# A change to a kernel

A Trainium2 kernel in raw Bass. Each change is traced through the code before it is run; then its result is given, and at the end why.

## The inputs

The reference program's inputs, by name, type and shape:

~~~text
x: float32 [64, 128, 256]
ctx_1024: float32 [64, 128, 256]
L0_attn_Wq: float32 [256, 1024]
L0_attn_bq: float32 [1024]
L0_attn_Wk: float32 [256, 1024]
L0_attn_Wv: float32 [256, 1024]
L0_attn_Wproj: float32 [1024, 256]
L0_attn_bproj: float32 [256]
L0_attn_Wr: float32 [256, 160]
L0_attn_br: float32 [160]
L0_attn_b_nd: float32 [10, 256]
L0_xattn_Wq: float32 [256, 256]
L0_xattn_Wk: float32 [256, 256]
L0_xattn_Wv: float32 [256, 256]
L0_xattn_Wo: float32 [256, 256]
L0_ffn_w_gate: float32 [8, 256]
L0_ffn_w_fc: float32 [8, 128, 256]
L0_ffn_w_proj: float32 [8, 256, 128]
~~~

## The kernel

This version passes the check below. Parts that the changes do not touch are left out, as marked.

~~~python
from contextlib import ExitStack
import concourse.bass as bass
from concourse import mybir
F32 = mybir.dt.float32
F32R = mybir.dt.float32r
U32 = mybir.dt.uint32
ALU = mybir.AluOpType
ACT = mybir.ActivationFunctionType
P = 128
BIG = 1.0e9
EPS = 1e-5
FILL = [
    ([("VX", 0, -1), ("Q", 1, 0)], [("K", 1, 0)]),
    ([("V", 1, 0)], [("WO", 0, -2)]),
    ([("Q", 2, 0)], [("K", 2, 0), ("LN2", 0, -2)]),
    ([("X2T", 0, -2), ("V", 2, 0)], [("Q", 3, 0)]),
    ([("K", 3, 0), ("RT", 0, -2)], [("V", 3, 0)]),
    ([("GATE", 0, -2)], [("XS", 0, 1), ("GT", 0, -2)]),
    ([("R", 0, 1), ("R", 1, 1)], [("C", 0, 1), ("C", 1, 1), ("R", 2, 1)]),
    ([("C", 2, 1), ("C", 3, 1), ("R", 3, 1)], [("C", 4, 1), ("C", 5, 1)]),
    ([("C", 6, 1), ("C", 7, 1)], [("X1C", 0, -1)]),
    ([("CS", 0, 0), ("WP", 0, 0)], []),
    ([("FC", 0, -2), ("FC", 1, -2)], [("FC", 2, -2), ("FC", 3, -2), ("LN1", 0, 0)]),
    ([("GB", 0, -2)], [("X1T", 0, 0), ("GB", 1, -2)]),
    ([("MO", 0, -2)], [("Q", 0, 1)]),
    ([("GB", 2, -2), ("MO", 1, -2)], [("K", 0, 1)]),
    ([("GB", 3, -2), ("MO", 2, -2)], [("V", 0, 1), ("MO", 3, -2)]),
    ([("QX", 0, 0)], [("LN3", 0, -2), ("KX", 0, 0)]),
]
SLOTS = len(FILL)
BANKED = {"Q": 4, "K": 4, "V": 4, "R": 4, "C": 8, "WP": 1, "X1T": 1, "QX": 1, "KX": 1, "VX": 1,
          "WO": 1, "X2T": 1, "RT": 1, "GT": 1, "FC": 4, "GB": 4}
BANK_ORDER = [it for a, b in FILL for it in a + b if it[0] in BANKED]
BANK = {(w, n): j % 2 for j, (w, n, _) in enumerate(BANK_ORDER)}
def decoder_kernel(nc, x, x_t, ctx_t, wq, bq, wk, wv, wproj, bproj, wr, br, b_rev,
                   xwq_t, xwk_t, xwv_t, xwo_t, wg_t, wfc_t, wpj_t, consts, out):
    B, T, E = x.shape
    NG = B // 2
    HD = wq.shape[1]
    H = 16
    DQ = HD // H
    NB = b_rev.shape[0]
    NE, I = wfc_t.shape[1], wfc_t.shape[2]
    XD = E // H
    KC = E // P
    N2 = 2 * T
    RW = 4 * NB
    R3 = 3 * RW
    ROW = 4 * T + T
    assert T == P and E == 2 * P and DQ == 64 and XD == 16 and I == P and NE == 8 and R3 <= P
    scratch = nc.dram_tensor("bias_scratch", [8, T * ROW], F32, kind="Internal").ap()
    with ExitStack() as es:
        def sb(name, cols, dt=F32, parts=P):
            return es.enter_context(nc.sbuf_tensor(name, [parts, cols], dt))
        def ps(name):
            return es.enter_context(nc.psum_tensor(name, [P, 512], F32))
        def sem(name):
            return es.enter_context(nc.semaphore(name))
        def pair(name, cols):
            return sb(name + "_hi", cols, F32R), sb(name + "_lo", cols, F32R)
# ... lines 61 to 65 left out
        wp_s = sb("wp_s", (HD // P) * E)
# ... lines 67 to 81 left out
        at = sb("at", 8 * N2)
# ... lines 83 to 90 left out
        xn = sb("xn", 2 * E)
# ... lines 92 to 96 left out
        x1 = sb("x1", 2 * E)
        x1_old = sb("x1_old", 2 * E)
        x1_t = pair("x1_t", KC * N2)
        qx = sb("qx", KC * N2)
        kx = [sb(f"kx{j}", KC * N2) for j in range(2)]
        vx = sb("vx", 2 * H * 2 * XD)
        ax = sb("ax", KC * N2)
        x2 = sb("x2", 2 * E)
        x2_t = pair("x2_t", KC * N2)
        logit = sb("logit", 2 * NE)
# ... lines 107 to 110 left out
        gate = sb("gate", 2 * NE)
        gate2 = sb("gate2", 2 * NE)
        g_t = (sb("g_t_hi", N2, F32R, NE), sb("g_t_lo", N2, F32R, NE))
        hg = pair("hg", 2 * N2)
        S = [ps("ps_s0"), ps("ps_s1")]
        TP = [ps("ps_t0"), ps("ps_t1")]
        AV = ps("ps_av")
        FB = [ps("ps_f0"), ps("ps_f1")]
        MOB = ps("ps_mo")
        pe = {w: sem(f"pe_{w}") for w in list(BANKED) + ["MO"]}
        ev = {w: sem(f"ev_{w}") for w in list(BANKED) + ["MO"]}
        scores = {h: sem(f"scores_{h}") for h in "AB"}
        masked = {h: sem(f"masked_{h}") for h in "AB"}
        exped = {h: sem(f"exped_{h}") for h in "AB"}
        inved = {h: sem(f"inved_{h}") for h in "AB"}
        normed = {h: sem(f"normed_{h}") for h in "AB"}
        turned = {h: sem(f"turned_{h}") for h in "AB"}
        prob_out = {h: sem(f"prob_out_{h}") for h in "AB"}
        summed = {h: sem(f"summed_{h}") for h in "AB"}
        av_out = {h: sem(f"av_out_{h}") for h in "AB"}
        x_split, x_split_lo = sem("x_split"), sem("x_split_lo")
        c_split, c_split_lo = sem("c_split"), sem("c_split_lo")
# ... lines 133 to 136 left out
        rstd_ready = [sem(f"rstd_ready{n}") for n in (1, 2, 3)]
        ln_done = [sem(f"ln_done{n}") for n in (1, 2, 3)]
        tops_ready, gexp_ready, gate_ready = sem("tops_ready"), sem("gexp_ready"), sem("gate_ready")
        gate_copied = sem("gate_copied")
        h_hi, h_lo = sem("h_hi"), sem("h_lo")
        ld_xt, ld_xn, ld_ct, st_out = sem("ld_xt"), sem("ld_xn"), sem("ld_ct"), sem("st_out")
        bias_w = [sem(f"bias_w{k}") for k in range(8)]
        bias_r = [sem(f"bias_r{k}") for k in range(8)]
# ... lines 145 to 153 left out
        eps_added = [sem(f"eps_added{n}") for n in (1, 2, 3)]
        def live(g):
            return not isinstance(g, int) or 0 <= g < NG
        def need(eng, s, value):
            if not isinstance(value, int) or value > 0:
                eng.wait_ge(s, value)
        def passed(eng, mark):
            eng.sem_inc(mark, 1)
        def heads_at(i, k):
            if k >= SLOTS:
                i, k = i + 1, k - SLOTS
            if k < 0:
                i, k = i - 1, k + SLOTS
            g = i if k < 8 else i - 1
            return ("A" if k < 8 else "B", g, k % 8) if live(g) else None
        def heads_before(i, k, d):
            k -= d
            while True:
                got = heads_at(i, k)
                if got or not isinstance(i, int):
                    return got
                k -= 8
                if 16 * i + k < 0:
                    return None
                while k < 0:
                    i, k = i - 1, k + SLOTS
        def rounds(eng, one_round):
            for i in (-1, 0, 1, 2):
                one_round(i)
            with eng.Fori(3, NG - 1) as i:
                one_round(i)
            for i in (NG - 1, NG, NG + 1):
                one_round(i)
        wq_d = wq.rearrange("(k p) n -> p k n", p=P)
        wk_d = wk.rearrange("(k p) n -> p k n", p=P)
        wv_d = wv.rearrange("(k p) n -> p k n", p=P)
        split_w = [
            (wq_d, wq_s, KC * HD, -1.0 / 8.0),
            (wk_d, wk_s, KC * HD, 1.0),
            (wv_d, wv_s, KC * HD, 1.0),
            (wr, wr_s, KC * 4 * R3, 1.0),
# ... lines 195 to 200 left out
        ]
        stages = [at[:, 0:2048], qkv[:, 0:2048]]
        NW = len(split_w)
        x_g = x.rearrange("(g s) t e -> g t s e", s=2)
        out_g = out.rearrange("(g s) t e -> g t s e", s=2)
        xt_g = x_t.rearrange("(k p) (g n) -> g p k n", p=P, n=N2)
        ct_g = ctx_t.rearrange("(k p) (g n) -> g p k n", p=P, n=N2)
        block = es.enter_context(nc.Block())
        @block.sync
        def _(sp):
            for n, (src, _, cols, _) in enumerate(split_w):
                if n >= 2:
                    sp.wait_ge(w_lo, n - 1)
                if src is wr:
                    for d in range(3):
                        for k in range(KC):
                            dst = stages[n % 2][:, k * 4 * R3:(k + 1) * 4 * R3].rearrange("p (b d n) -> p b d n", b=4, d=3)
                            sp.dma_start(dst[:, :, d, :], wr[k * P:(k + 1) * P, :].rearrange("p (b n) -> p b n", b=4)
                                         ).then_inc(ld_w[n % 2], 16)
                else:
                    dst = stages[n % 2][:, 0:cols]
                    if len(src.shape) == 3:
                        dst = dst.rearrange("p (k n) -> p k n", k=KC)
                    sp.dma_start(dst, src).then_inc(ld_w[n % 2], 16)
                if n == 0:
                    sp.dma_start(const[:, :], consts[:, :]).then_inc(ld_c[19], 16)
                    sp.dma_start(wp_s[:, :].rearrange("p (c n) -> p c n", n=E),
                                 wproj.rearrange("(c p) n -> p c n", p=P)).then_inc(ld_c[0], 16)
                    sp.dma_start(wo_s[:, :].rearrange("p (c n) -> p c n", n=E),
# ... lines 230 to 235 left out
                    for d in range(3):
                        for h in range(4):
                            sp.dma_start(c_s[0][d * RW + h * NB:d * RW + (h + 1) * NB, h * T:(h + 1) * T],
                                         b_rev[:, :]).then_inc(ld_c[7 + 4 * d + h], 16)
                    for k in range(8):
                        sp.dma_start(scratch[k, :].rearrange("(t w) -> t w", w=ROW)[:, 4 * T:ROW],
                                     c_s[1][:, 0:T]).then_inc(pad_w, 16)
            def one_round(i):
                for k in range(SLOTS):
                    if k == 0 and live(i):
                        need(sp, ev["WP"], i)
                        sp.dma_start(xn[:, :].rearrange("p (s e) -> p s e", s=2), x_g[i]).then_inc(ld_xn, 16)
                    if k == 0 and live(i + 1):
                        need(sp, c_split, i)
                        need(sp, c_split_lo, i)
                        sp.dma_start(raw[:, :].rearrange("p (k n) -> p k n", k=KC), xt_g[i + 1]).then_inc(ld_xt, 16)
                    if k == 6 and live(i):
                        need(sp, x_split, i + 2 if live(i + 1) else NG)
                        need(sp, x_split_lo, i + 2 if live(i + 1) else NG)
                        sp.dma_start(raw[:, :].rearrange("p (k n) -> p k n", k=KC), ct_g[i]).then_inc(ld_ct, 16)
                    for what, n, off in FILL[k][0] + FILL[k][1]:
                        if what == "C" and live(i + off):
                            need(sp, ev["C"], 8 * (i + off) + n + 1)
                            passed(sp, sp_passed)
                            need(sp, bias_r[n], 16 * (i + off))
                            if isinstance(i, int) and i + off == 0 and n == 0:
                                sp.wait_ge(pad_w, 128)
                            sp.dma_start(scratch[n, :].rearrange("(t w) -> t w", w=ROW)[:, 0:4 * T],
                                         c_s[n % 2][:, :]).then_inc(bias_w[n], 16)
                    g, m = (i, k + 4) if k < 4 else (i + 1, k - 12)
                    if (k < 4 or k >= 12) and live(g):
                        sp.wait_ge(bias_w[m], 16 * (g + 1))
                        passed(sp, sp_passed)
                        need(sp, masked["A"], 32 * g + 4 * (m - 4) + 4)
                        sp.dma_start(bias[m % 4][:, :],
                                     scratch[m, T - 1:T - 1 + T * (ROW - 1)].rearrange("(t w) -> t w", w=ROW - 1)[:, 0:4 * T]
                                     ).then_inc(bias_r[m], 16)
                    if k == 15 and live(i - 2):
                        need(sp, ln_done[2], i - 1)
                        sp.dma_start(out_g[i - 2], x2[:, :].rearrange("p (s e) -> p s e", s=2)).then_inc(st_out, 16)
            rounds(sp, one_round)
            sp.wait_ge(st_out, 16 * NG)
        @block.tensor
        def _(te):
            te.wait_ge(w_lo, NW)
            te.wait_ge(const_dve, 6)
            te.wait_ge(const_pool, 5)
            te.wait_ge(ld_c[19], 16)
            te.wait_ge(ld_c[0], 16)
            te.wait_ge(ld_c[1], 16)
            users = [None, None]
            def free_bank(i, what, n):
                b = BANK[(what, n)]
                if users[b] is not None:
                    w, m, g = users[b]
                    need(te, ev[w], BANKED[w] * g + m + 1)
                return FB[b]
            def three(out_ap, stationary, moving, first, last):
                nc.tensor.matmul(out_ap, stationary(0), moving(0), start=first, stop=False)
                nc.tensor.matmul(out_ap, stationary(0), moving(1), start=False, stop=False)
                return nc.tensor.matmul(out_ap, stationary(1), moving(0), start=False, stop=last)
            def k3(t, k, n):
                return t[:, k * n:(k + 1) * n]
            def item(i, what, n, off):
                g = i + off
                if not live(g):
                    return
                if what == "MO":
                    te.wait_ge(h_hi, 4 * g + n + 1)
                    te.wait_ge(h_lo, 4 * g + n + 1)
                    if n == 0:
                        need(te, ev["MO"], g)
                    for e in range(2):
                        for s in range(2):
                            for a, b in ((0, 0), (0, 1), (1, 0)):
                                last = nc.tensor.matmul(
                                    MOB[:, s * E:(s + 1) * E], hg[a][:, e * N2 + s * T:e * N2 + (s + 1) * T],
                                    k3(wpj_s[b], 2 * n + e, E), start=(n == 0 and e == 0 and s == 0 and a == 0 and b == 0),
                                    stop=(n == 3 and e == 1 and a == 1), skip_group_check=True)
                    last.then_inc(pe["MO"], 1)
                    return
                if what not in BANKED:
                    return
                F = free_bank(i, what, n)
                if what in "QK":
                    if n == 0:
                        te.wait_ge(x_split_lo, g + 1)
                    w = wq_s if what == "Q" else wk_s
                    for j in range(2):
                        c = 2 * n + j
                        for k in range(KC):
                            last = three(F[:, j * N2:(j + 1) * N2],
                                         lambda a: w[a][:, k * HD + c * P:k * HD + (c + 1) * P],
                                         lambda a: k3(xt[a], k, N2), k == 0, k == KC - 1)
                elif what == "V":
                    for s in range(2):
# ... lines 332 to 335 left out
                elif what == "R":
                    te.wait_ge(x_split_lo, g + 1)
                    for k in range(KC):
                        last = three(F[0:R3, 0:N2],
                                     lambda a: wr_s[a][:, (k * 4 + n) * R3:(k * 4 + n + 1) * R3],
                                     lambda a: k3(xt[a], k, N2), k == 0, k == KC - 1)
                elif what == "C":
                    hb, s = n // 2, n % 2
                    te.wait_ge(ev_rs, 4 * g + hb + 1)
                    last = nc.tensor.matmul(F[:, :], r_st[hb % 2][0:R3, s * T:(s + 1) * T], toep[0:R3, :],
                                            start=True, stop=True)
                elif what == "WP":
                    te.wait_ge(av_out["A"], 8 * g + 8)
                    for s in range(2):
                        for c in range(8):
                            last = nc.tensor.matmul(F[:, s * E:(s + 1) * E], at[:, c * N2 + s * T:c * N2 + (s + 1) * T],
                                                    k3(wp_s, c, E), start=c == 0, stop=c == 7)
                elif what in ("X1T", "X2T"):
                    src, done = (x1, ln_done[0]) if what == "X1T" else (x2, ln_done[1])
                    te.wait_ge(done, g + 1)
                    for k in range(KC):
                        for s in range(2):
                            last = nc.tensor.transpose(F[:, k * N2 + s * T:k * N2 + (s + 1) * T],
                                                       src[:, s * E + k * P:s * E + (k + 1) * P], ident[:, :])
                elif what in ("QX", "KX"):
                    if what == "QX":
                        te.wait_ge(ev["X1T"], g + 1)
                    else:
                        te.wait_ge(c_split_lo, g + 1)
                    w, mov = (xwq_s, x1_t) if what == "QX" else (xwk_s, ct)
                    for c in range(KC):
                        for k in range(KC):
                            last = three(F[:, c * N2:(c + 1) * N2],
                                         lambda a: w[a][:, k * E + c * P:k * E + (c + 1) * P],
                                         lambda a: k3(mov[a], k, N2), k == 0, k == KC - 1)
                elif what == "VX":
                    te.wait_ge(c_split_lo, g + 1)
                    for s in range(2):
                        for k in range(KC):
                            last = three(F[:, s * E:(s + 1) * E],
                                         lambda a: ct[a][:, k * N2 + s * T:k * N2 + (s + 1) * T],
                                         lambda a: k3(xwv_s[a], k, E), k == 0, k == KC - 1)
                elif what == "WO":
                    te.wait_ge(av_out["B"], 8 * g + 8)
                    for s in range(2):
                        for c in range(KC):
                            last = nc.tensor.matmul(F[:, s * E:(s + 1) * E], ax[:, c * N2 + s * T:c * N2 + (s + 1) * T],
                                                    k3(wo_s, c, E), start=c == 0, stop=c == KC - 1)
                elif what == "RT":
                    te.wait_ge(ev["X2T"], g + 1)
                    for s in range(2):
                        for k in range(KC):
# ... lines 388 to 394 left out
                elif what == "GB":
                    te.wait_ge(ev["GT"], g + 1)
                    for e in range(2):
                        nc.tensor.matmul(F[:, e * N2:(e + 1) * N2], one_r[:, 2 * n + e:2 * n + e + 1].to_broadcast([NE, P]), g_t[0][:, :], start=True, stop=False)
                        last = nc.tensor.matmul(F[:, e * N2:(e + 1) * N2], one_r[:, 2 * n + e:2 * n + e + 1].to_broadcast([NE, P]), g_t[1][:, :],
                                                start=False, stop=True)
                elif what == "FC":
                    for e in range(2):
                        for k in range(KC):
                            last = three(F[:, e * N2:(e + 1) * N2],
                                         lambda a: wfc_s[a][:, k * NE * I + (2 * n + e) * I:k * NE * I + (2 * n + e + 1) * I],
                                         lambda a: k3(x2_t[a], k, N2), k == 0, k == KC - 1)
                last.then_inc(pe[what], 1)
                users[BANK[(what, n)]] = (what, n, g)
            def score(i, k):
# ... lines 410 to 420 left out
                else:
                    te.wait_ge(ev["QX"], g + 1)
                    te.wait_ge(ev["KX"], g + 1)
                for h in range(4):
                    if kind == "A":
# ... lines 426 to 433 left out
            def turn(i, k):
                got = heads_at(i, k)
                if got is None:
                    return
                kind, g, m = got
                te.wait_ge(normed[kind], 8 * g + m + 1)
                back = heads_before(i, k, 2)
                if back:
                    need(te, prob_out[back[0]], 8 * back[1] + back[2] + 1)
                for h in range(4):
                    last = nc.tensor.transpose(TP[k % 2][:, h * T:(h + 1) * T], prob[k % 2][:, h * T:(h + 1) * T], ident[:, :])
                last.then_inc(turned[kind], 1)
            def weigh(i, k):
# ... lines 447 to 457 left out
                else:
                    te.wait_ge(ev["VX"], g + 1)
                for h in range(4):
                    rhs = prob_t[k % 2][:, h * T:(h + 1) * T]
# ... lines 462 to 471 left out
            def one_round(i):
                if not isinstance(i, int):
                    for what, n, off in BANK_ORDER[-2:]:
                        users[BANK[(what, n)]] = (what, n, i - 1 + off)
                for k in range(SLOTS):
                    score(i, k + 1)
                    for it in FILL[k][0]:
                        item(i, *it)
                    turn(i, k)
                    for it in FILL[k][1]:
                        item(i, *it)
                    weigh(i, k)
                if not isinstance(i, int):
                    for what, n, off in BANK_ORDER[-2:]:
                        users[BANK[(what, n)]] = (what, n, NG - 2 + off)
            rounds(te, one_round)
        @block.scalar
        def _(act):
            for n, (src, dst, cols, f) in enumerate(split_w):
                act.wait_ge(ld_w[n % 2], 16 * sum(3 * KC if split_w[j][0] is wr else 1 for j in range(n % 2, n + 1, 2)))
                nc.scalar.activation(dst[0][:, 0:cols], stages[n % 2][:, 0:cols], ACT.Copy, scale=f).then_inc(w_hi, 1)
            act.wait_ge(const_dve, 6)
# ... lines 494 to 497 left out
            def item(i, what, n, off):
# ... lines 499 to 501 left out
                F = FB[BANK[(what, n)]] if what in BANKED else None
                if what == "Q":
                    act.wait_ge(pe["Q"], 4 * g + n + 1)
                    need(act, scores["A"], 8 * g + 2 * (n - 2) + 2)
                    for j in range(2):
# ... lines 507 to 510 left out
                elif what == "K":
                    act.wait_ge(pe["K"], 4 * g + n + 1)
                    need(act, scores["A"], 8 * g + 2 * (n - 2) + 2)
                    for j in range(2):
# ... lines 515 to 517 left out
                elif what == "V":
                    act.wait_ge(pe["V"], 4 * g + n + 1)
                    need(act, summed["A"], 8 * g + 2 * (n - 2) + 2)
                    nc.scalar.activation(v_s[:, (n % 2) * 512:(n % 2 + 1) * 512], F[:, :], ACT.Copy).then_inc(ev["V"], 1)
                elif what == "R":
                    act.wait_ge(pe["R"], 4 * g + n + 1)
                    need(act, ev_rs, 4 * g + n)
                    nc.scalar.activation(r_f[0:R3, :], F[0:R3, 0:N2], ACT.Identity,
                                         bias=br_s[0:R3, n:n + 1]).then_inc(ev["R"], 1)
                elif what in ("X1T", "X2T"):
                    t, s, last = (x1_t, x1t_hi, pe["QX"]) if what == "X1T" else (x2_t, x2t_hi, pe["FC"])
                    act.wait_ge(pe[what], g + 1)
                    need(act, last, g if what == "X1T" else 4 * g)
                    nc.scalar.activation(t[0][:, :], F[:, :], ACT.Copy).then_inc(s, 1)
                elif what == "QX":
                    act.wait_ge(pe["QX"], g + 1)
                    need(act, scores["B"], 8 * g)
                    nc.scalar.activation(qx[:, :], F[:, :], ACT.Copy).then_inc(ev["QX"], 1)
                elif what == "GATE":
                    act.wait_ge(tops_ready, g + 1)
                    nc.scalar.activation(gsc[:, 2:4], gsc[:, 0:2], ACT.Exp).then_inc(gexp_ready, 1)
                elif what == "FC":
                    act.wait_ge(pe["FC"], 4 * g + n + 1)
                    need(act, pe["WP"], (i + 1) if live(i) else NG)
                    nc.scalar.activation(at[:, n * 512:(n + 1) * 512], F[:, :], ACT.Gelu).then_inc(ev["FC"], 1)
            def exps(i, k):
                got = heads_at(i, k)
                if got is None:
                    return
                kind, g, m = got
                p = prob[k % 2]
                for h in range(4):
                    act.wait_ge(masked[kind], 32 * g + 4 * m + h + 1)
                    nc.scalar.activation(p[:, h * T:(h + 1) * T], p[:, h * T:(h + 1) * T], ACT.Exp,
                                         bias=low[k % 2][:, h:h + 1], scale=-1.0,
                                         accum_out=total[k % 2][:, h:h + 1]).then_inc(exped[kind], 1)
            def av(i, k):
# ... lines 555 to 560 left out
                if kind == "A":
# ... lines 562 to 564 left out
                    dst = at[:, :].rearrange("p (c s t) -> p c s t", c=8, s=2)[:, 2 * hb:2 * hb + 2, s, :]
                    nc.scalar.activation(dst, AV[:, 0:2 * T].rearrange("p (c t) -> p c t", c=2), ACT.Copy).then_inc(av_out["A"], 1)
                else:
                    if m == 0:
                        need(act, pe["WO"], g)
                    r = 32 * hb
                    dst = ax[r:r + 32, :].rearrange("p (c s t) -> p c s t", c=2, s=2)[:, :, s, :]
                    nc.scalar.activation(dst, AV[r:r + 32, 0:2 * T].rearrange("p (c t) -> p c t", c=2), ACT.Copy).then_inc(av_out["B"], 1)
            def one_round(i):
                for k in range(SLOTS):
                    exps(i, k + 1)
                    for it in FILL[k][0] + FILL[k][1]:
                        item(i, *it)
                    av(i, k)
            rounds(act, one_round)
        @block.vector
        def _(dve):
# ... lines 582 to 601 left out
            dve.wait_ge(pad_w, 128)
            def norm_stats(F, res, g, which, n_sem):
                ch = ln_chain[which]
                nc.vector.tensor_tensor(y[:, :], F, res, ALU.add).then_inc(n_sem, 1)
                dve.wait_ge(n_sem, g + 1)
                for s in range(2):
                    nc.vector.bn_stats(stat[:, 6 * s:6 * s + 6], y[:, s * E:(s + 1) * E]).then_inc(ch, 1)
                dve.wait_ge(ch, 2 * g + 2)
                passed(dve, dve_passed)
                for s in range(2):
                    nc.vector.bn_aggr(mv[:, 2 * s:2 * s + 2], stat[:, 6 * s:6 * s + 6]).then_inc(stats_ready[which], 1)
            def norm_apply(dst, g, which):
                dve.wait_ge(rstd_ready[which], g + 1)
                for s in range(2):
                    last = nc.vector.tensor_scalar(dst[:, s * E:(s + 1) * E], y[:, s * E:(s + 1) * E],
                                                   mv[:, 2 * s:2 * s + 1], rstd[which][:, 2 + s:3 + s], ALU.subtract, ALU.mult)
                last.then_inc(ln_done[which], 1)
            def item(i, what, n, off):
                g = i + off
                if not live(g):
                    return
                F = FB[BANK[(what, n)]] if what in BANKED else None
                if what == "XS":
                    dve.wait_ge(ld_xt, 16 * (g + 1))
                    need(dve, pe["V"], 4 * g)
                    nc.vector.tensor_copy(xt[0][:, :], raw[:, :]).then_inc(x_split, 1)
                elif what == "CS":
                    dve.wait_ge(ld_ct, 16 * (g + 1))
                    need(dve, pe["VX"], g)
                    nc.vector.tensor_copy(ct[0][:, :], raw[:, :]).then_inc(c_split, 1)
                elif what == "R":
                    dve.wait_ge(ev["R"], 4 * g + n + 1)
                    need(dve, pe["C"], 8 * g + 2 * (n - 2) + 2)
                    r = r_st[n % 2][0:R3, :]
                    nc.vector.tensor_scalar(r, r_f[0:R3, :], pick[0:R3, 2:3], None, ALU.mult).then_inc(r_rounded, 1)
# ... lines 637 to 639 left out
                elif what == "C":
                    dve.wait_ge(pe["C"], 8 * g + n + 1)
                    if n >= 2:
                        dve.wait_ge(bias_w[n - 2], 16 * (g + 1))
                    else:
                        need(dve, bias_w[n + 6], 16 * g)
                    nc.vector.tensor_tensor(c_s[n % 2][:, :].rearrange("p (h t) -> p h t", h=4),
                                            F[:, :].rearrange("p (h t) -> p h t", h=4),
                                            cmask[:, :].unsqueeze(1).to_broadcast([P, 4, T]), ALU.add).then_inc(ev["C"], 1)
                elif what == "WP":
                    dve.wait_ge(pe["WP"], g + 1)
                    dve.wait_ge(xn_ready, g + 1)
                    need(dve, ln_done[1], g - 1)
                    need(dve, ev_rs, 4 * (i + 2 if live(i + 1) else NG))
                    norm_stats(F[:, :], xn[:, :], g, 0, ev["WP"])
                elif what == "LN1":
                    need(dve, x1_kept, g)
                    need(dve, pe["X1T"], g)
                    norm_apply(x1, g, 0)
                elif what in ("X1T", "X2T"):
                    t, s = (x1_t, x1t_hi) if what == "X1T" else (x2_t, x2t_hi)
                    dve.wait_ge(s, g + 1)
                    nc.vector.tensor_tensor(t[1][:, :], F[:, :], t[0][:, :].bitcast(F32), ALU.subtract).then_inc(ev[what], 1)
                elif what == "KX":
                    dve.wait_ge(pe["KX"], g + 1)
                    need(dve, scores["B"], 8 * g)
                    for j in range(2):
                        last = nc.vector.tensor_scalar(kx[j][:, :], F[:, :], pick[:, j:j + 1], None, ALU.mult)
                    last.then_inc(ev["KX"], 1)
                elif what == "VX":
                    dve.wait_ge(pe["VX"], g + 1)
                    need(dve, summed["B"], 8 * g)
                    for s in range(2):
                        dst = vx[:, s * 512:(s + 1) * 512].rearrange("p (h a d) -> p h a d", a=4, d=XD)[:, :, 0:4:3, :]
                        last = nc.vector.tensor_copy(dst, F[:, s * E:(s + 1) * E].rearrange("p (h a d) -> p h a d", a=2, d=XD))
                    last.then_inc(ev["VX"], 1)
                elif what == "WO":
                    dve.wait_ge(pe["WO"], g + 1)
                    dve.wait_ge(x1_kept, g + 1)
                    need(dve, ln_done[2], g)
                    norm_stats(F[:, :], x1_old[:, :], g, 1, ev["WO"])
                elif what == "LN2":
                    need(dve, st_out, 16 * g)
                    norm_apply(x2, g, 1)
                elif what == "RT":
                    dve.wait_ge(pe["RT"], g + 1)
                    nc.vector.tensor_copy(logit[:, :], F[:, 0:2 * NE]).then_inc(ev["RT"], 1)
                    dve.wait_ge(ev["RT"], g + 1)
                    passed(dve, dve_passed)
                    for s in range(2):
                        nc.vector.max(top[:, 8 * s:8 * s + 8], logit[:, NE * s:NE * s + NE]).then_inc(rt_chain, 1)
                    dve.wait_ge(rt_chain, 5 * g + 2)
# ... lines 692 to 698 left out
                    nc.vector.tensor_tensor(gsc[:, 0:2].unsqueeze(2), ranked[:, :, 1:2], ranked[:, :, 0:1],
                                            ALU.subtract).then_inc(tops_ready, 1)
                elif what == "GATE":
                    dve.wait_ge(gexp_ready, g + 1)
                    dve.wait_ge(rt_chain, 5 * g + 5)
# ... lines 704 to 709 left out
                    for s in range(2):
                        nc.vector.tensor_scalar(gate2[:, NE * s:NE * s + NE], iota8[:, :], topf[:, 8 * s + 1:8 * s + 2],
                                                gsc[:, 2 + s:3 + s], ALU.is_equal, ALU.mult).then_inc(ga_chain, 1)
                    need(dve, pe["GT"], g)
                    for s in range(2):
                        last = nc.vector.tensor_scalar(gate[:, NE * s:NE * s + NE], iota8[:, :], topf[:, 8 * s:8 * s + 1],
# ... lines 716 to 718 left out
                    nc.vector.tensor_tensor(gate[:, :], gate[:, :], gate2[:, :], ALU.add).then_inc(gate_ready, 1)
                elif what == "GT":
                    dve.wait_ge(pe["GT"], g + 1)
                    need(dve, pe["GB"], 4 * g)
                    nc.vector.tensor_copy(g_t[0][:, :], F[0:NE, 0:N2]).then_inc(gate_copied, 1)
                    dve.wait_ge(gate_copied, g + 1)
                    nc.vector.tensor_tensor(g_t[1][:, :], F[0:NE, 0:N2], g_t[0][:, :].bitcast(F32),
                                            ALU.subtract).then_inc(ev["GT"], 1)
                elif what == "GB":
                    dve.wait_ge(pe["GB"], 4 * g + n + 1)
                    dve.wait_ge(ev["FC"], 4 * g + n + 1)
                    h = at[:, n * 512:(n + 1) * 512]
                    nc.vector.tensor_tensor(h, h, F[:, :], ALU.mult).then_inc(ev["GB"], 1)
                    dve.wait_ge(ev["GB"], 4 * g + n + 1)
                    need(dve, pe["MO"], 4 * g + n)
                    nc.vector.tensor_copy(hg[0][:, :], h).then_inc(h_hi, 1)
                elif what == "LN3":
                    dve.wait_ge(pe["MO"], 4 * g + 4)
                    need(dve, ln_done[0], i + 1 if live(i) else NG)
                    norm_stats(MOB[:, :], x2[:, :], g, 2, ev["MO"])
                    norm_apply(x2, g, 2)
            def mask(i, k):
                got = heads_at(i, k)
                if got is None:
                    return
                kind, g, m = got
                dve.wait_ge(scores[kind], 8 * g + m + 1)
                if kind == "A":
                    dve.wait_ge(bias_r[m], 16 * (g + 1))
                back = heads_before(i, k, 2)
                if back:
                    need(dve, turned[back[0]], 8 * back[1] + back[2] + 1)
                passed(dve, dve_passed)
                for h in range(4):
                    add = bias[m % 4][:, h * T:(h + 1) * T] if kind == "A" else xmask[:, :]
                    nc.vector.tensor_tensor_reduce(prob[k % 2][:, h * T:(h + 1) * T], S[k % 2][:, h * T:(h + 1) * T], add,
                                                   1.0, 3.0e38, ALU.add, ALU.min,
                                                   low[k % 2][:, h:h + 1]).then_inc(masked[kind], 1)
            def invert(i, k):
                got = heads_at(i, k)
                if got is None:
                    return
                kind, g, m = got
                dve.wait_ge(exped[kind], 32 * g + 4 * m + 4)
                nc.vector.reciprocal(inv[k % 2][:, :], total[k % 2][:, :]).then_inc(inved[kind], 1)
            def prob_copy(i, k):
                got = heads_at(i, k)
                if got is None:
                    return
                kind, g, m = got
                dve.wait_ge(turned[kind], 8 * g + m + 1)
                back = heads_before(i, k, 2)
                if back:
                    need(dve, summed[back[0]], 8 * back[1] + back[2] + 1)
                nc.vector.tensor_copy(prob_t[k % 2][:, :], TP[k % 2][:, :]).then_inc(prob_out[kind], 1)
            def one_round(i):
                for k in range(SLOTS):
                    mask(i, k + 1)
                    for it in FILL[k][0]:
                        item(i, *it)
                    prob_copy(i, k)
                    invert(i, k + 1)
                    for it in FILL[k][1]:
                        item(i, *it)
            rounds(dve, one_round)
        @block.gpsimd
        def _(pool):
# ... lines 786 to 793 left out
            def root(g, which):
                pool.wait_ge(stats_ready[which], 2 * g + 2)
                passed(pool, pool_passed)
                r = rstd[which]
                nc.gpsimd.tensor_scalar(r[:, 0:2], mv[:, 1:4:2], EPS, 1.0, ALU.add, ALU.mult).then_inc(eps_added[which], 1)
                pool.wait_ge(eps_added[which], g + 1)
                nc.gpsimd.tensor_tensor(r[:, 2:4], r[:, 0:2], halfpow[:, :], ALU.pow).then_inc(rstd_ready[which], 1)
            def item(i, what, n, off):
                g = i + off
                if not live(g):
                    return
                if what == "XS":
                    pool.wait_ge(x_split, g + 1)
                    nc.gpsimd.tensor_tensor(xt[1][:, :], raw[:, :], xt[0][:, :].bitcast(F32), ALU.subtract).then_inc(x_split_lo, 1)
                elif what == "CS":
                    pool.wait_ge(c_split, g + 1)
                    nc.gpsimd.tensor_tensor(ct[1][:, :], raw[:, :], ct[0][:, :].bitcast(F32), ALU.subtract).then_inc(c_split_lo, 1)
                elif what == "WP":
                    root(g, 0)
                elif what == "WO":
                    root(g, 1)
                elif what == "LN3":
                    root(g, 2)
                elif what == "X1C":
                    pool.wait_ge(ln_done[0], g + 1)
                    need(pool, ev["WO"], g)
                    passed(pool, pool_passed)
                    nc.gpsimd.tensor_scalar(x1_old[:, :], x1[:, :], 1.0, 1.0, ALU.mult, ALU.mult).then_inc(x1_kept, 1)
                elif what == "GB":
                    pool.wait_ge(h_hi, 4 * g + n + 1)
                    nc.gpsimd.tensor_tensor(hg[1][:, :], at[:, n * 512:(n + 1) * 512], hg[0][:, :].bitcast(F32),
                                            ALU.subtract).then_inc(h_lo, 1)
            def normalise(i, k):
                got = heads_at(i, k)
                if got is None:
                    return
                kind, g, m = got
                pool.wait_ge(inved[kind], 8 * g + m + 1)
                p = prob[k % 2][:, :].rearrange("p (h t) -> p h t", h=4)
                nc.gpsimd.tensor_tensor(p, p, inv[k % 2][:, :].unsqueeze(2).to_broadcast([P, 4, T]), ALU.mult).then_inc(normed[kind], 1)
            def one_round(i):
                for k in range(SLOTS):
                    if k == 1 and live(i):
                        pool.wait_ge(ld_xn, 16 * (i + 1))
                        xs = xn[:, :].rearrange("p (s e) -> p s e", s=2)
                        nc.gpsimd.tensor_tensor(xs, xs, bproj_s[:, :].unsqueeze(1).to_broadcast([P, 2, E]), ALU.add).then_inc(xn_ready, 1)
                    for it in FILL[k][0]:
                        item(i, *it)
                    normalise(i, k + 1)
                    for it in FILL[k][1]:
                        item(i, *it)
            rounds(pool, one_round)
def kernel(**inputs):
# ... lines 847 to 850 left out
    B, T, E = a["x"].shape
    NE = a["L0_ffn_w_gate"].shape[0]
# ... lines 853 to 879 left out
    aps = {k: nc.dram_tensor(f"in_{k}", v.shape, mybir.dt.from_np(v.dtype), kind="ExternalInput").ap() for k, v in arrays.items()}
    out = nc.dram_tensor("out", (B, T, E), F32, kind="ExternalOutput").ap()
# ... lines 882 to 885 left out
~~~

## The check

Each version is built for the chip and then run in the instruction-level simulator with its race detector on. The run must end, and the outputs must be finite and agree with the reference within bounds. A version can fail by a data race, a semaphore race, a deadlock, NaN or inf, wrong values, a read of memory that it has not written, or a refusal by the build. The simulator fills memory that was never written with NaN and refuses most reads of bytes that still belong to an earlier tile.

## Change 1, to the kernel above

~~~diff
--- before.py
+++ after.py
@@ -10,25 +10,25 @@
 BIG = 1.0e9
 EPS = 1e-5
 FILL = [
-    ([("VX", 0, -1), ("Q", 1, 0)], [("K", 1, 0)]),
-    ([("V", 1, 0)], [("WO", 0, -2)]),
-    ([("Q", 2, 0)], [("K", 2, 0), ("LN2", 0, -2)]),
-    ([("X2T", 0, -2), ("V", 2, 0)], [("Q", 3, 0)]),
-    ([("K", 3, 0), ("RT", 0, -2)], [("V", 3, 0)]),
-    ([("GATE", 0, -2)], [("XS", 0, 1), ("GT", 0, -2)]),
-    ([("R", 0, 1), ("R", 1, 1)], [("C", 0, 1), ("C", 1, 1), ("R", 2, 1)]),
-    ([("C", 2, 1), ("C", 3, 1), ("R", 3, 1)], [("C", 4, 1), ("C", 5, 1)]),
-    ([("C", 6, 1), ("C", 7, 1)], [("X1C", 0, -1)]),
-    ([("CS", 0, 0), ("WP", 0, 0)], []),
-    ([("FC", 0, -2), ("FC", 1, -2)], [("FC", 2, -2), ("FC", 3, -2), ("LN1", 0, 0)]),
-    ([("GB", 0, -2)], [("X1T", 0, 0), ("GB", 1, -2)]),
-    ([("MO", 0, -2)], [("Q", 0, 1)]),
-    ([("GB", 2, -2), ("MO", 1, -2)], [("K", 0, 1)]),
-    ([("GB", 3, -2), ("MO", 2, -2)], [("V", 0, 1), ("MO", 3, -2)]),
-    ([("QX", 0, 0)], [("LN3", 0, -2), ("KX", 0, 0)]),
+    ([("K", 1, 0), ("LN3", 0, -3)], [("WO", 0, -2)]),
+    ([("Q", 2, 0), ("WON", 0, -2)], [("QX", 0, -1), ("LN2", 0, -2)]),
+    ([("K", 2, 0)], [("V", 2, 0), ("X2T", 0, -2)]),
+    ([("Q", 3, 0)], [("KX", 0, -1), ("RT", 0, -2)]),
+    ([("K", 3, 0)], [("V", 3, 0)]),
+    ([("XS", 0, 1), ("GATE", 0, -2)], [("VX", 0, -1)]),
+    ([("R", 0, 1), ("GT", 0, -2)], [("Q", 0, 1)]),
+    ([("R", 1, 1), ("C", 0, 1), ("X1C", 0, -1)], [("K", 0, 1), ("C", 1, 1)]),
+    ([("CS", 0, 0), ("C", 2, 1), ("WP", 0, 0)], [("R", 2, 1), ("C", 3, 1)]),
+    ([("R", 3, 1), ("C", 4, 1), ("WP", 1, 0)], [("C", 5, 1), ("WPN", 0, 0)]),
+    ([("FC", 0, -2), ("FC", 1, -2), ("LN1", 0, 0)], [("FC", 2, -2), ("FC", 3, -2)]),
+    ([("X1T", 0, 0), ("GB", 0, -2)], [("Q", 1, 1)]),
+    ([("GB", 1, -2), ("MO", 0, -2)], [("V", 0, 1), ("C", 6, 1)]),
+    ([("GB", 2, -2), ("MO", 1, -2)], [("V", 1, 1), ("C", 7, 1)]),
+    ([("GB", 3, -2)], [("MO", 2, -2)]),
+    ([], [("MO", 3, -2), ("MON", 0, -2)]),
 ]
 SLOTS = len(FILL)
-BANKED = {"Q": 4, "K": 4, "V": 4, "R": 4, "C": 8, "WP": 1, "X1T": 1, "QX": 1, "KX": 1, "VX": 1,
+BANKED = {"Q": 4, "K": 4, "V": 4, "R": 4, "C": 8, "X1T": 1, "QX": 1, "KX": 1, "VX": 1,
           "WO": 1, "X2T": 1, "RT": 1, "GT": 1, "FC": 4, "GB": 4}
 BANK_ORDER = [it for a, b in FILL for it in a + b if it[0] in BANKED]
 BANK = {(w, n): j % 2 for j, (w, n, _) in enumerate(BANK_ORDER)}
@@ -117,8 +117,8 @@
         AV = ps("ps_av")
         FB = [ps("ps_f0"), ps("ps_f1")]
         MOB = ps("ps_mo")
-        pe = {w: sem(f"pe_{w}") for w in list(BANKED) + ["MO"]}
-        ev = {w: sem(f"ev_{w}") for w in list(BANKED) + ["MO"]}
+        pe = {w: sem(f"pe_{w}") for w in list(BANKED) + ["WP", "MO"]}
+        ev = {w: sem(f"ev_{w}") for w in list(BANKED) + ["WP", "MO"]}
         scores = {h: sem(f"scores_{h}") for h in "AB"}
         masked = {h: sem(f"masked_{h}") for h in "AB"}
         exped = {h: sem(f"exped_{h}") for h in "AB"}
@@ -182,7 +182,7 @@
                 one_round(i)
             with eng.Fori(3, NG - 1) as i:
                 one_round(i)
-            for i in (NG - 1, NG, NG + 1):
+            for i in (NG - 1, NG, NG + 1, NG + 2):
                 one_round(i)
         wq_d = wq.rearrange("(k p) n -> p k n", p=P)
         wk_d = wk.rearrange("(k p) n -> p k n", p=P)
@@ -242,8 +242,8 @@
                                      c_s[1][:, 0:T]).then_inc(pad_w, 16)
             def one_round(i):
                 for k in range(SLOTS):
-                    if k == 0 and live(i):
-                        need(sp, ev["WP"], i)
+                    if k == 4 and live(i):
+                        need(sp, st_out, 16 * (i - 2))
                         sp.dma_start(xn[:, :].rearrange("p (s e) -> p s e", s=2), x_g[i]).then_inc(ld_xn, 16)
                     if k == 0 and live(i + 1):
                         need(sp, c_split, i)
@@ -270,9 +270,9 @@
                         sp.dma_start(bias[m % 4][:, :],
                                      scratch[m, T - 1:T - 1 + T * (ROW - 1)].rearrange("(t w) -> t w", w=ROW - 1)[:, 0:4 * T]
                                      ).then_inc(bias_r[m], 16)
-                    if k == 15 and live(i - 2):
-                        need(sp, ln_done[2], i - 1)
-                        sp.dma_start(out_g[i - 2], x2[:, :].rearrange("p (s e) -> p s e", s=2)).then_inc(st_out, 16)
+                    if k == 1 and live(i - 3):
+                        sp.wait_ge(ln_done[2], i - 2)
+                        sp.dma_start(out_g[i - 3], xn[:, :].rearrange("p (s e) -> p s e", s=2)).then_inc(st_out, 16)
             rounds(sp, one_round)
             sp.wait_ge(st_out, 16 * NG)
         @block.tensor
@@ -304,7 +304,7 @@
                     te.wait_ge(h_hi, 4 * g + n + 1)
                     te.wait_ge(h_lo, 4 * g + n + 1)
                     if n == 0:
-                        need(te, ev["MO"], g)
+                        te.wait_ge(ev["WP"], i + 1 if live(i) else NG)
                     for e in range(2):
                         for s in range(2):
                             for a, b in ((0, 0), (0, 1), (1, 0)):
@@ -313,6 +313,16 @@
                                     k3(wpj_s[b], 2 * n + e, E), start=(n == 0 and e == 0 and s == 0 and a == 0 and b == 0),
                                     stop=(n == 3 and e == 1 and a == 1), skip_group_check=True)
                     last.then_inc(pe["MO"], 1)
+                    return
+                if what == "WP":
+                    te.wait_ge(av_out["A"], 8 * g + 7 + n)
+                    if n == 0:
+                        need(te, ev["MO"], g - 2)
+                    for c in range(8):
+                        last = nc.tensor.matmul(MOB[:, n * E:(n + 1) * E], at[:, c * N2 + n * T:c * N2 + (n + 1) * T],
+                                                wp_s[:, c * E:(c + 1) * E], start=c == 0, stop=c == 7)
+                    if n == 1:
+                        last.then_inc(pe["WP"], 1)
                     return
                 if what not in BANKED:
                     return
@@ -344,12 +354,6 @@
                     te.wait_ge(ev_rs, 4 * g + hb + 1)
                     last = nc.tensor.matmul(F[:, :], r_st[hb % 2][0:R3, s * T:(s + 1) * T], toep[0:R3, :],
                                             start=True, stop=True)
-                elif what == "WP":
-                    te.wait_ge(av_out["A"], 8 * g + 8)
-                    for s in range(2):
-                        for c in range(8):
-                            last = nc.tensor.matmul(F[:, s * E:(s + 1) * E], at[:, c * N2 + s * T:c * N2 + (s + 1) * T],
-                                                    k3(wp_s, c, E), start=c == 0, stop=c == 7)
                 elif what in ("X1T", "X2T"):
                     src, done = (x1, ln_done[0]) if what == "X1T" else (x2, ln_done[1])
                     te.wait_ge(done, g + 1)
@@ -646,12 +650,12 @@
                     nc.vector.tensor_tensor(c_s[n % 2][:, :].rearrange("p (h t) -> p h t", h=4),
                                             F[:, :].rearrange("p (h t) -> p h t", h=4),
                                             cmask[:, :].unsqueeze(1).to_broadcast([P, 4, T]), ALU.add).then_inc(ev["C"], 1)
-                elif what == "WP":
+                elif what == "WPN":
                     dve.wait_ge(pe["WP"], g + 1)
                     dve.wait_ge(xn_ready, g + 1)
                     need(dve, ln_done[1], g - 1)
                     need(dve, ev_rs, 4 * (i + 2 if live(i + 1) else NG))
-                    norm_stats(F[:, :], xn[:, :], g, 0, ev["WP"])
+                    norm_stats(MOB[:, :], xn[:, :], g, 0, ev["WP"])
                 elif what == "LN1":
                     need(dve, x1_kept, g)
                     need(dve, pe["X1T"], g)
@@ -673,13 +677,13 @@
                         dst = vx[:, s * 512:(s + 1) * 512].rearrange("p (h a d) -> p h a d", a=4, d=XD)[:, :, 0:4:3, :]
                         last = nc.vector.tensor_copy(dst, F[:, s * E:(s + 1) * E].rearrange("p (h a d) -> p h a d", a=2, d=XD))
                     last.then_inc(ev["VX"], 1)
-                elif what == "WO":
+                elif what == "WON":
                     dve.wait_ge(pe["WO"], g + 1)
                     dve.wait_ge(x1_kept, g + 1)
                     need(dve, ln_done[2], g)
-                    norm_stats(F[:, :], x1_old[:, :], g, 1, ev["WO"])
+                    norm_stats(FB[BANK[("WO", 0)]][:, :], x1_old[:, :], g, 1, ev["WO"])
                 elif what == "LN2":
-                    need(dve, st_out, 16 * g)
+                    need(dve, ev["MO"], g)
                     norm_apply(x2, g, 1)
                 elif what == "RT":
                     dve.wait_ge(pe["RT"], g + 1)
@@ -732,11 +736,13 @@
                     dve.wait_ge(ev["GB"], 4 * g + n + 1)
                     need(dve, pe["MO"], 4 * g + n)
                     nc.vector.tensor_copy(hg[0][:, :], h).then_inc(h_hi, 1)
-                elif what == "LN3":
+                elif what == "MON":
                     dve.wait_ge(pe["MO"], 4 * g + 4)
                     need(dve, ln_done[0], i + 1 if live(i) else NG)
                     norm_stats(MOB[:, :], x2[:, :], g, 2, ev["MO"])
-                    norm_apply(x2, g, 2)
+                elif what == "LN3":
+                    dve.wait_ge(ev["WP"], i if live(i) else NG)
+                    norm_apply(xn, g, 2)
             def mask(i, k):
                 got = heads_at(i, k)
                 if got is None:
@@ -808,11 +814,11 @@
                 elif what == "CS":
                     pool.wait_ge(c_split, g + 1)
                     nc.gpsimd.tensor_tensor(ct[1][:, :], raw[:, :], ct[0][:, :].bitcast(F32), ALU.subtract).then_inc(c_split_lo, 1)
-                elif what == "WP":
+                elif what == "WPN":
                     root(g, 0)
-                elif what == "WO":
+                elif what == "WON":
                     root(g, 1)
-                elif what == "LN3":
+                elif what == "MON":
                     root(g, 2)
                 elif what == "X1C":
                     pool.wait_ge(ln_done[0], g + 1)
@@ -833,7 +839,7 @@
                 nc.gpsimd.tensor_tensor(p, p, inv[k % 2][:, :].unsqueeze(2).to_broadcast([P, 4, T]), ALU.mult).then_inc(normed[kind], 1)
             def one_round(i):
                 for k in range(SLOTS):
-                    if k == 1 and live(i):
+                    if k == 5 and live(i):
                         pool.wait_ge(ld_xn, 16 * (i + 1))
                         xs = xn[:, :].rearrange("p (s e) -> p s e", s=2)
                         nc.gpsimd.tensor_tensor(xs, xs, bproj_s[:, :].unsqueeze(1).to_broadcast([P, 2, E]), ALU.add).then_inc(xn_ready, 1)
~~~

### Trace

1. The diff, in order.
 - FILL: Q0/K0/V0, Q1 and V1 move to the previous round (offset 1); QX, KX, VX use offset -1; new items WP 0, WP 1, WPN, WON, MON; LN3 at offset -3.
 - BANKED loses WP, so banks FB[0], FB[1] are dealt again by parity; pe and ev keep a WP semaphore.
 - rounds: an extra tail round NG+2.
 - sync: xn load moves to slot 4 behind st_out; the store reads xn at slot 1 of round g+3.
 - tensor: WP goes to MOB in two halves; MO waits ev["WP"].
 - vector: WPN and MON read MOB; WON is split from WO; LN3 writes xn; LN2 waits ev["MO"].
 - pool: root follows WPN, WON, MON; the bproj add moves to slot 5.

2. Bank parity. Per slot, banked items number: k0 K1,WO; k1 Q2,QX; k2 K2,V2,X2T; k3 Q3,KX,RT; k4 K3,V3; k5 VX; k6 R0,GT,Q0; k7 R1,C0,K0,C1; k8 C2,R2,C3; k9 R3,C4,C5; k10 FC0..3; k11 X1T,GB0,Q1; k12 GB1,V0,C6; k13 GB2,V1,C7; k14 GB3; k15 none. The sum is 2+2+3+3+2+1+3+4+3+3+4+3+3+3+1 = 40, even, so alternation holds across rounds. The last two are C7 (index 38, bank 0) and GB3 (39, bank 1). In the loop, users is seeded with BANK_ORDER[-2:], i.e. C7 at i-1+1 = i and GB3 at i-3. Both are live for i from 3 to NG-2. After the loop the seed is NG-2+off: C7 at NG-1, GB3 at NG-4. These match round NG-2.

3. Can an idle bank user be skipped in the Python rounds? users is updated only by live items, so the last real user is waited for. Its release line is ev[w] at BANKED*g+n+1. The Q and K release increments are in left-out lines, unchanged by the diff.

4. Do items keep one n order per group? Q of group g: Q0 at k6 and Q1 at k11 of round g-1, then Q2 k1, Q3 k3 of round g. K: K0 k7 of g-1, K1 k0, K2 k2, K3 k4. V: V0 k12, V1 k13 of g-1, V2 k2, V3 k4. C: C0..C7 at k7,7,8,8,9,9,12,13. R: k6,7,8,9. All are ascending, so the counted semaphores stay meaningful.

5. Does xt survive? XS of g+1 is at k5 of round g; vector waits `need(dve, pe["V"], 4 * g)` with g meaning g+1, so V3 of the old group, PE slot 4. V3 comes after Q3 and K3 (k3, k4 before it), so every Q and K read has completed, since matmuls complete in order. R reads are earlier. This closes. The raw buffer: xt load at k0 of round g waits c_split of g; ct load at k6 waits x_split of i+2. CS at k8 waits ld_ct. The order is unaltered.

6. Q0 and Q1 writes against scores. Q n waits scores["A"] >= 8g+2(n-2)+2. Q0 of g+1 needs 8(g+1)-2 = 8g+6: score head m=5, issued on PE by score(i,4). Q0 is read at act k6: met. Q1 needs 8g+8: head 7, score(i,6): at k11 met. Q2 of g at k1 needs 8g+2: head 1, score(i,0) issued at k=15 of the preceding round for k=16, head 0, then k0 head 1, before k1: met. Q3 at k3 needs 8g+4: head 3, score at k2: met. K0 at k7 as Q0, K1 at k0 needs 8g; K2 k2 needs 8g+2; K3 k4 needs 8g+4: met. Reader side: head m needs hb = m//2; head 2 is scored at PE k1 and needs Q1, K1 (K1 at k0); head 4 at k3 needs Q2 (k1), K2 (k2); head 6 at k5 needs Q3 (k3), K3 (k4). Met.

7. V: V0 needs summed["A"] 8g'-2 = head 5, weigh k5; at k12 met. V1 needs head 7: met. V2 at k2 needs 8g+2, head 1, weigh(i,1): met. V3 at k4 needs head 3, weigh k3: met. Weigh of head 4 at k4 uses V2 (k2); head 6 at k6 uses V3. Met.

8. B heads: heads_at for k>=8 gives g = i-1. QX(-1) at k1, KX k3, VX k5 of round i, all group i-1, before score(i,7) of head 0. QX act waits scores["B"] >= 8(i-1): last round's B heads; head 7 is k=15, scored at k14 of round i-1. Fine. ct: CS of group i at k8 of round i waits pe["VX"] >= i, VX of i-1 at k5. KX of i-1 at k3 precedes VX on PE. KX waits c_split_lo g+1: CS in round g. Good. x1_t: X1T at k11 round g; act waits pe["QX"] >= g, QX g-1 in round g at k1. QX waits ev X1T g+1. Good.

9. x1: LN1 of g at k10 waits x1_kept >= g, X1C(-1) at k7 round g is group g-1; its pool wait ln_done[0] >= g, ev["WO"] >= g-1: WON of g-2 at k1 round g. Good. WON(g) in round g+2 waits x1_kept g+1, copied in round g+1. Good. Is x1_old overwritten before WON's read? X1C of g' needs ev WO g', which is incremented by the tensor_tensor reading x1_old. Good.

10. WO bank: WO at k0 index 1, bank 1; WON, releasing ev["WO"], is at vector k1 list one. Next bank-1 user is QX (index 3), PE k1 list two. QX's wait depends on vector k1 list one: mask(i,2) first. mask(i,2) needs score(i,2), PE start of k1, before QX. WON needs WO. Good. WO waits av_out["B"] 8g+8, round g+1, slot 15: av at act end of k15. WO issues at PE k0 list two, after turn(0). Turn(0) needs normed, produced independently. Good.

11. y, mv chain: WPN at k9 fills y, LN1 k10 consumes; MON k15, LN3 next round k0; WON k1, LN2 k1. WPN waits ln_done[1] g-1 (LN2 of g-2, k1 round g); MON waits ln_done[0] i+1; WON(g=i-2) waits ln_done[2] >= i-2, LN3 of i-3 at k0. Good. LN3's norm_apply waits rstd_ready from pool MON root, pool k15. Pool's order: normalise(i, 16) before the second list; prior tasks do not depend on LN3.

12. norm_apply writes xn; xn holders: load k4 of i, bproj k5, WPN reads k9. LN3 of i-3 at k0 of round i waits ev["WP"] >= i, WPN of group i-1. Store at k1 waits ln_done[2] >= i-2. Load at k4 waits st_out >= 16(i-2): store i-3 makes i-2 stores. Good. For i <= 2 the need is nonpositive: does load i=1 wait for WPN 0's read of xn? At rounds 1 and 2 the value is -16 and 0, so no wait appears there. The sync queue must be ordered otherwise: before round 1 k4, sync waited at `need(sp, ev["C"], 8 * (i + off) + n + 1)` in round 0 for C6 and C7 (slots 12, 13) of group 1. Vector does C6 at k12 after WPN at k9; norm_stats has the blocking `dve.wait_ge(n_sem, g + 1)`, so the xn read had completed before C6 was issued. Sync's observation of ev["C"] >= 16 therefore follows the read transitively. Group 2 does likewise for round 2.

13. Does pool's bproj write of xn precede the load too? WPN waits xn_ready, so yes.

14. MOB sharing. WP 0 at PE k8 needs ev["MO"] >= g-2: MON of g-3 in round g-1, k15. MO of i-2 at k12 waits ev["WP"] >= i+1. Tail: i=NG gives NG. WP0 in round i with g=i needs i-2 MONs: groups 0..i-3. Good. WP 0 with start clears bits of the bank; WP 1 start clears again, but half 0 is finished; data stays. MO has start once at (n,e,s,a,b)=0; s=1 columns find bits clear and overwrite. The WP s=1 bits were cleared by that start. Good.

15. WP 0 placement: it waits av_out["A"] >= 8g+7. Head order m: s = ?, hb = m//2 — A has two sequences and heads m pairs (hb, s), s = m%2 as in C. Half n=0 needs m=6, value 8g+7. av(i,6) on act is k6, av(i,7) k7. Good. Only WP 1's completion signals; in order. at overwritten by FC act k10 waits pe["WP"] i+1. Read at WP k8,k9: fine. av A writes at at k0.. of round i: previous GB readers at group i-3, k14, and pool h_lo; the guard is in left-out lines 562-564. The FC/GB/MO offsets are unchanged, and av's slot too, so that guard covers the same order.

16. Deadlock at WP 0: vector and act dependencies. PE k8 list one: CS no-op, C2, WP 0. C2 waits ev_rs 4g+2 for hb=1, i.e. R1 (k7) rounded by vector k7. C4 at k9 list one needs hb=2: R2 at k8 list two, fine. C6 at k12 needs R3 at k9: fine. R2's vector part needs pe["C"] >= 8g+2: C1 at k7. R3's needs C3, PE k8 list two. Good. Vector R3 at k9 list one, then C4.

17. C vector waits: C n>=2 waits bias_w[n-2], stored by sync. Sync at k7 stores C0, C1; k8 C2, C3. Sync waits bias_r[n] 16g', then at slots k>=12 reads bias m=k-12 group i+1, waiting bias_w[m]. m=4 at k0, ... m=6 k2, written at k12 of the previous round. Read of m at slots k12..15 for m 0..3 happens after C6's write in slot order; bias reading of m=0 waits masked["A"] 32g'-12, head 4 of the old group: done. Deadlock possibility: sync k1 store waits ln_done[2] >= i-2, LN3 at vector k0 of round i. Sync blocks there before bias m=5 load at k1. Vector k0 mask(i,1) needs bias m=1, loaded at k13. Fine. Sync k4 load waits the store completion; bias m=7 at k3 precedes it.

18. WPN's ev_rs wait: `need(dve, ev_rs, 4 * (i + 2 if live(i + 1) else NG))` demands 4(i+2): all four R of group i+1 processed before WPN at k9 list two. R3's vector part is k9 list one. The producer of ev_rs is either vector (lines 637-639 left out) or earlier in the same item; R3 precedes WPN, so it can be met. R3 needs act's R3 at k9: act waits ev_rs 4g+3, R2 at k8: met.

19. Vector/PE cross at k9: R3 bank: index 23 (0-based: k8 starts 20: C2 20, R2 21, C3 22, R3 23, C4 24, C5 25, FC0 26). R3 bank 1 waits for R2 release by act. C4 waits C3... bank 0 users C2, C3, in even indexes: C2 20, C3 22, C4 24. C3 released by vector k8. Good. FC0 at PE k10 (26, bank 0) waits C4; FC1 waits C5; FC2 waits ev FC 1, act k10. act FC waits pe WP: PE k9. Good. X1T index 30 waits ev FC3, and LN1 at vector k10. GB0 index 31 waits FC's bank user; also ev["GT"], k6. Vector X1T needs x1t_hi from act k11. GB0 vector waits ev FC. Q1 index 32 waits X1T's ev at vector k11 list one. Good.

20. GT: index 13, bank 1, PE k6; GATE vector k5, act GATE k5, tops_ready from RT at vector k3 list two. RT needs X2T ev: vector X2T k2 list two, needs x1t_hi-type act k2. X2T needs LN2, vector k1. FC of g reads x2_t; X2T act waits pe["FC"] 4g: fine. x2: LN2 overwrites x2 after ev["MO"] >= g, the MON read of x2 for g-1; RT's x2 use is through x2_t or X2T reads. X2T's PE reads of x2 finished before ev MO through the MO chain. MON reads x2 in round g+2 k15; LN2 of the next group is round g+3 k1. Good.

21. PE item "WPN", "WON", "MON", "X1C" return at `if what not in BANKED`. In other engines' item, F is None for WP; vector and act have no WP branch left, so they fall through. FC's `need(act, pe["WP"], ...)` uses the retained key. Vector `WO` has no branch now. MO's first write at k12: WPN of k9 gives ev WP. MON waits ln_done[0], LN1 k10. Good.

22. A start of PE in the first rounds: round -1 now runs Q0 of group 0 at k6 after XS(0,1) at k5: XS waits ld_xt 16, loaded at round -1 k0. Q0 waits x_split_lo. at stages: av writes come later. V0 in round -1 writes v_s; qkv, a load-stage buffer, is written by Q0's act, after act's own split loop; pool's or vector's lo split reads of qkv finish before PE passes w_lo >= NW, which precedes pe["Q"]. Good. Tail: round NG+2 holds LN3 of NG-1 and its store; WP live fails there, LN3 waits ev["WP"] NG. The final st_out wait is 16*NG. With the loop's round i=3, st_out 16*(i-2)=16 is correct.

23. Weighing: every reordered wait has its producer earlier. The riskiest new access is xn, shared by load, bias add, residual read and final normalised write; ev["WP"], ln_done[2] and st_out order it, and the ev["C"] wait covers rounds 1 and 2. MOB is guarded by ev["WP"] and ev["MO"]. What remains open is the race detector's view of the transitive order and the left-out guards in score, weigh and av. The forecast is a pass.

Verdict before the run: it passes the check (chance of passing: 70 in 100).

### Result

The version failed with a data race.

~~~text
RaceCondition: Single-core race (core 0)
WRITE(xn) without proper synchronization with prior op READ(xn) that updates st_out to 480, but this WRITE only waited on st_out >= 464. The prior op is SDMA packets on HWDGE queue of SP (qSPDynamicHW) engines 0,1,2,3,4,5,6,7,8,9,10,11,12,13,14,15 (#680 on engine 0).
Prior Instruction I-524 :  SP DMACopy wait:S[ln_done3]>=30 out=[dt.float32@out_set+1900544:[[256, 128], [32768, 2], [1, 256]]] in=[dt.float32@xn_set:[[512, 128], [256, 2], [1, 256]]] queue=qSPDynamicHW mode=Copy oob_is_err=True cce_op=AluOpType.bypass single_packet=False ant_dge_precooked=True  update:S[st_out]+=16
Current Instruction I-7861 : DVE TensorScalarPtr wait:S[rstd_ready3]>=31 out=[dt.float32@xn_set:[[512, 128], [1, 256]]] in=[dt.float32@y_set:[[512, 128], [1, 256]], dt.float32@mv_set:[[4, 128], [1, 1]], dt.float32@rstd3_set+2:[[4, 128], [1, 1]]] op0=AluOpType.subtract reverse0=False op1=AluOpType.mult reverse1=False apply_transpose=False is_tensor_scalar_addr=False is_scalar_tensor_tensor=False is_tensor_tensor_scan=False negate_second_output=False 
~~~

## Trying a fix

The message pairs the SP store reading xn, which raises st_out to 480, with the DVE write of xn that waits for rstd_ready3 at 31. The store waits for ln_done3 at 30, so it is group 29, 480 = 16 * 30; the write is `norm_apply(xn, g, 2)` of group 30. In a live round the xn load waits for the preceding store, and WPN and LN3 follow that load. The last load, round NG-1, waits only for 16 * 29 = 464. So NG is 32, and rounds 33 and 34 overwrite xn with no load between store and LN3. Moving the final result into xn set this off. LN3 must itself wait for 16 * g once `live(i)` is false; live rounds already have that order. The same wait covers group 31.

~~~diff
--- before.py
+++ after.py
@@ -743,4 +743,6 @@
                 elif what == "LN3":
                     dve.wait_ge(ev["WP"], i if live(i) else NG)
+                    if not live(i):
+                        dve.wait_ge(st_out, 16 * g)
                     norm_apply(xn, g, 2)
             def mask(i, k):
~~~

Group 30 now waits for 480 and group 31 for 496, the counts of all earlier stores. Each awaited store stands at slot 1 of the previous round and needs only the previous LN3, so no cycle forms. The current store increments after ln_done[2], hence after the wait. MO in the tail lacks a direct ev["MO"] wait, but h_hi follows the blocking MON. A fault in the last two rounds could still be hidden; that risk is small. Chance of passing: 90 in 100.

The patched version passed the check.

The run confirms that the added wait orders the tail's overwrites behind the stores; the patched version was not run on a chip. It cures the fault and keeps all of the change. For group 29 in round NG the 464 wait repeats order that the last load already gave, so it adds nothing there. The printed code shows no other place to mend.

## Why change 1 failed

A compute engine may overwrite a DMA's source only after it knows the DMA complete, for example because the DMA's full completion increment has been waited for, directly or through other waits. The rule comes from the code and the message; the Trainium skill adds that engines synchronise only through semaphores and that a DMA is finished only at its full increment. Before the change, LN2's `need(dve, st_out, 16 * g)` protected x2 ahead of both of its writes; the change removed it. A chip could store overwritten rows if the store ran late (not run).

The trace in hindsight. Step 12 failed. It wrote "LN3 of i-3 at k0 of round i waits ev["WP"] >= i" and closed it, checking the load against earlier accesses but never asking what orders this LN3 after the store of group i-4. Step 22 visited the tail, "LN3 waits ev["WP"] NG", and checked only that it ends. Substituting i=NG+1 shows that the constant NG adds nothing, that `live(i)` suppresses the load, and that no printed vector line of the failing version waits for `st_out`; the diff itself deletes the LN2 one. Step 23 then named `xn` as riskiest and let "st_out order it", although in the printed lines only sync waits for that semaphore.

Step 20 also misplaces GT: R0 has index 13 and GT index 14, bank 0, not bank 1. The alternation still holds, so this changes nothing. Step 17 reverses two sync lines: at k1 the bias m=5 load stands before the store's `sp.wait_ge(ln_done[2], i - 2)`, so the first bias load held back is m=6 at k2; its conclusion stands. Three smaller slips are also harmless: step 1 says that Q0, K0 and V0 move to offset 1, which they already had; it also lists WP 0 as a new item, although the old FILL has it; and steps 6 and 8 name `score(i,4)`, `score(i,6)` and `score(i,7)` by slot, although slot k calls `score(i, k + 1)`. The open point in step 23, the checker's view of transitive order, was not the cause: the patched version passed with that order unchanged.

To carry over. When a store's source moves to a buffer whose next writer is guarded only through the next group's load, run the drain rounds after the last load and require each overwrite to be ordered after the preceding store, by its own wait or through other waits. List every deleted store wait with the buffer it protected.
